# A change to a kernel

A Trainium2 kernel in raw Bass. Each change is traced through the code before it is run; then its result is given, and at the end why.

## The inputs

From the reference program:

~~~python
kernel_name = 'mk_vit_tower_cls_d1_tok_img1024_r4_9cdd1b'
~~~

The reference program's inputs, by name, type and shape:

~~~text
x: float32 [64, 3, 96, 96]
cls_tok: float32 [1, 1, 256]
L0_tok_pixel_masks: float32 [4, 1, 168, 168]
L0_tok_conv_w: float32 [256, 3, 14, 14]
L0_tok_class_emb: float32 [256]
L0_tok_la_ln_q_g: float32 [256]
L0_tok_la_ln_q_b: float32 [256]
L0_tok_la_wq: float32 [256, 256]
L0_tok_la_ln_kv_g: float32 [256]
L0_tok_la_ln_kv_b: float32 [256]
L0_tok_la_wkv: float32 [256, 512]
L0_tok_la_proj_w: float32 [256, 256]
L0_tok_la_proj_b: float32 [256]
L0_tok_ga_ln_q_g: float32 [256]
L0_tok_ga_ln_q_b: float32 [256]
L0_tok_ga_wq: float32 [256, 256]
L0_tok_ga_ln_kv_g: float32 [256]
L0_tok_ga_ln_kv_b: float32 [256]
L0_tok_ga_wkv: float32 [256, 512]
L0_tok_ga_proj_w: float32 [256, 256]
L0_tok_ga_proj_b: float32 [256]
L0_tok_mod_w: float32 [256, 256]
L0_tok_mod_b: float32 [256]
L0_attn_Wq: float32 [256, 128]
L0_attn_Wk: float32 [256, 32]
L0_attn_Wv: float32 [256, 64]
L0_attn_Wp: float32 [256, 256]
L0_attn_bp: float32 [256]
L0_ffn_gate_w: float32 [256, 8]
L0_ffn_gate_up_w: float32 [8, 256, 1024]
L0_ffn_down_w: float32 [8, 512, 256]
~~~

## The kernel

This version passes the check below. Parts that the changes do not touch are left out, as marked.

~~~python
from contextlib import ExitStack
import numpy as np
import concourse.bass as bass
import concourse.mybir as mybir
from concourse.alu_op_type import AluOpType as ALU
F32 = mybir.dt.float32
F32R = mybir.dt.float32r
ACT = mybir.ActivationFunctionType
AX = mybir.AxisListType
P = 128
B = 64
PATCH, GRID = 14, 6
KC = 3 * PATCH * PATCH
KCH = [(k * P, min(P, KC - k * P)) for k in range(-(-KC // P))]
C = 256
CC = C // P
NW = 9
TILES = 2 * NW
GT = 3
GROUPS = TILES // GT
HL, DL = 8, 32
T = 6
H, DQ, DV, KG = 16, 8, 16, 4
HS = H // 2
QW, KW, VW = H * DQ, KG * DQ, KG * DV
E, F = 8, 512
FQ = F // P
RT = 3
ROWS = RT * P
EPS = 1e-5
HI, LO = 0, 1
PRODUCTS = [(HI, HI), (HI, LO), (LO, HI)]
COL_TILES = (2, 0, 1)
# ... lines 34 to 40 stand in the diff
BLOCKS = [(0, 3), (3, 5), (5, 6)]
PAIR_AT = [0]
# ... lines 43 to 49 stand in the diff
    at, out = 0, {}
    for name, width in items:
        out[name] = (at, width)
# ... lines 53 to 59 left out
CON_W, CON_N = columns([("ident", P), ("alibi", PAIRS * HS), ("headmask", CC * HL), ("expand", C),
                        ("earlier", E * E), ("later", E * E)])
BIAS_W, BIAS_N = columns([("proj_b", C), ("mod_b", C), ("bp", C)])
FFN_A, FFN_B = CC * 2 * P, C
FFN_N = FQ * (FFN_A + FFN_B)
LNS = ["conv0", "conv1", "class", "conv2", "conv3", "red0", "conv4", "conv5", "red1",
       "pool0", "in0", "pool1", "in1", "in2", "mid0", "mid1", "mid2"]
# ... lines 67 to 73 stand in the diff
    [f"kv{i}" for i in range(1, TILES, KV_BANKS)] + ["gscore", "ctx0", "ctx2"],
    [f"kv{i}" for i in range(2, TILES, KV_BANKS)] + ["grep", "ctx1"],
    [f"kv{i}" for i in range(3, TILES, KV_BANKS)] + ["qkv0", "gproj", "wp2"],
]
SPLIT_N = max(2 * 2 * len(KCH) * GT * P + 2 * len(KCH) * C + 2 * 2 * CC * GT * P + 2 * CC * 2 * C,
              FQ * 2 * FFN_A + 2 * 2 * FQ * FFN_B + 2 * 2 * FQ * ROWS + 2 * CC * ROWS)
def tower_kernel(nc, xa, xb, conv_w, tok_w, att_w, consts, biases, rows, ffn_w, out):
    ctx = ExitStack()
    with ctx:
        def sb(name, shape, dt=F32):
            return ctx.enter_context(nc.sbuf_tensor(name, shape, dt))
        def sem(name):
            return ctx.enter_context(nc.semaphore(name))
# ... lines 87 to 105 left out
        kv_rows = sb("kv_rows", [P, 3, NW, C])
# ... lines 107 to 110 left out
        pn = sb("pn", [P, 2, NW, HL])
# ... lines 112 to 118 left out
        poolT = sb("poolT", [P, CC, 2 * P])
        clsm = sb("clsm", [P, CC])
        clsT = sb("clsT", [P, CC])
        tokT = sb("tokT", [P, CC])
# ... lines 123 to 132 left out
        lg = sb("lg", [P, RT, E])
# ... lines 134 to 141 left out
        wgt = sb("wgt", [P, RT, E])
        def carve(space, *shapes):
            at, views = 0, []
            for shape in shapes:
                n = int(np.prod(shape))
                v, at = space[:, at:at + n], at + n
                names = "abcd"[:len(shape)]
                views.append(v if len(shape) == 1 else v.rearrange(f"p ({' '.join(names)}) -> p {' '.join(names)}", **dict(zip(names, shape))))
            assert at <= space.shape[1]
            return views
        red, redb, rednorm, q_rows, redsum = carve(window[:, :], *[(2, C)] * 5)
        vprod = sb("vprod", [P, NW, C])
# ... lines 154 to 157 left out
        b_raw = ffn_raw[:, :, FQ * FFN_A:].rearrange("p s (q n) -> p s q n", q=FQ)
        xs, cws, lns, wkvs = carve(split[:, :], (2, 2, len(KCH) * GT * P), (2, len(KCH), C),
                                   (2, 2, CC * GT * P), (2, CC * 2 * C))
        aws, bws, hids, ms = carve(split[:, :], (FQ, 2, FFN_A), (2, 2, FQ * FFN_B), (2, 2 * FQ, ROWS), (2, CC, ROWS))
        (hT,) = carve(tok[:, 0:CC * 3 * C], (CC, T, 2, B))
        (qk,) = carve(vprod[:, :, :].rearrange("p n c -> p (n c)"), (PAIRS, HS * DQ))
        pv_at = [i * (i + 1) // 2 for i in range(T + 1)]
# ... lines 165 to 173 stand in the diff
        bank = [ctx.enter_context(nc.psum_tensor(f"bank{i}", [P, 512], F32)) for i in range(8)]
        def w_tok(name, *dims):
            a, n = TOK_W[name]
# ... lines 177 to 184 left out
        wqkv, wp, gate = w_att("qkv"), w_att("wp"), w_att("gate")
# ... lines 186 to 188 left out
        ident = const("ident")
# ... lines 190 to 192 left out
        filled = [sem(f"filled{i}") for i in range(8)]
# ... lines 194 to 199 left out
        hid_hi, hid_split, hid_zero = sem("hid_hi"), sem("hid_split"), sem("hid_zero")
        x_in = [sem(f"x_in{g}") for g in range(GROUPS)]
        cw_in, tok_in, att_in, con_in = sem("cw_in"), sem("tok_in"), sem("att_in"), sem("con_in")
        bias_in, ffn_in = sem("bias_in"), [sem(f"ffn_in{i}") for i in range(2)]
        init_done = sem("init_done")
        stats_done, moments_done, veps_done = sem("stats_done"), sem("moments_done"), sem("veps_done")
        rstd_done, normed_done = sem("rstd_done"), sem("normed_done")
        redb_done = sem("redb_done")
        x0_hi, x0_split = sem("x0_hi"), sem("x0_split")
        x_lo_step = sem("x_lo_step")
# ... lines 210 to 215 stand in the diff
        gexp_done, gstep = sem("gexp_done"), sem("gstep")
        tok_cols = sem("tok_cols")
        base_done, hb_done = sem("base_done"), sem("hb_done")
        att_step, aexp_done, ctx_done = sem("att_step"), sem("aexp_done"), sem("ctx_done")
        route_step, rexp_done = sem("route_step"), sem("rexp_done")
        gate_ready, up_ready, silu_done, hid_done = sem("gate_ready"), sem("up_ready"), sem("silu_done"), sem("hid_done")
        down_done, acc_done, out_done = sem("down_done"), sem("acc_done"), sem("out_done")
        def wait_free(eng, b, name):
            n = FILLS[b].index(name)
            if n:
                eng.wait_ge(drained[b], n)
        def wait_full(eng, b, name):
            eng.wait_ge(filled[b], FILLS[b].index(name) + 1)
        def wait_copied(eng, b, name):
            eng.wait_ge(drained[b], FILLS[b].index(name) + 1)
        def wait_split(eng, g):
            if g == 0:
                eng.wait_ge(x0_split, GT)
            elif g < POOL_FROM:
                eng.wait_ge(x_split, g)
            else:
                eng.wait_ge(x_split_pool, g - POOL_FROM + 1)
        def wait_normed(eng, name):
            eng.wait_ge(normed_done, LNS.index(name) + 1)
        def spread(ap, axis, n):
            ap = ap.unsqueeze(axis)
# ... lines 242 to 247 stand in the diff
            sp.dma_start(cw_raw[:, 0:4, :], conv_w[0:4 * P, :].rearrange("(k p) c -> p k c", p=P)).then_inc(cw_in, 16)
            sp.dma_start(cw_raw[0:KCH[4][1], 4, :], conv_w[4 * P:KC, :]).then_inc(cw_in, 16)
# ... lines 250 to 279 left out
        def _(pe):
# ... lines 281 to 294 left out
            def turn(b, name, pieces):
                wait_free(pe, b, name)
                for n, piece in enumerate(pieces):
                    mm = pe.transpose(bank[b][:, n * P:(n + 1) * P], piece, ident)
                mm.then_inc(filled[b], 1)
# ... lines 300 to 347 left out
            def tail_agg(wt):
                wait_free(pe, 0, f"agg{wt}")
                pe.wait_ge(vprod_step, VSTEPS * (wt + 1))
                for c in range(CC):
                    for n in range(GT):
                        mm = pe.matmul(bank[0][:, c * P:(c + 1) * P], vprod[:, n, c * P:(c + 1) * P], ident,
                                       start=(n == 0), stop=(n == GT - 1))
                mm.then_inc(filled[0], 1)
# ... lines 356 to 405 left out
            keys_values_group(5)
            def turn_in(j):
# ... lines 408 to 430 stand in the diff
                wait_free(pe, b, f"wp{j}")
                n = CTX_ORDER.index(TOKENS[j][0])
                for half in range(2):
                    mm = pe.matmul(bank[b][:, 0:C], ctxT[:, half, n:n + 2, :].rearrange("p t b -> p (t b)"), wp[:, half, :],
                                   start=(half == 0), stop=(half == 1))
                mm.then_inc(filled[b], 1)
# ... lines 437 to 439 left out
            def router(j, b):
                wait_copied(pe, b, f"mid{j}")
                n = COL_TILES.index(j)
                for c in range(CC):
                    for m, (px, pw) in enumerate(PRODUCTS):
                        mm = pe.matmul(bank[4][:, j * E:(j + 1) * E], ms[:, px, c, n * P:(n + 1) * P], gsplit[:, pw, c, :],
                                       start=(c == 0 and m == 0), stop=(c == CC - 1 and m == 2))
                return mm
            tail_agg(0)
            tail_proj(0)
            pe.wait_ge(att_in, 16)
            pe.wait_ge(tok_cols, 1)
# ... lines 452 to 464 stand in the diff
            wait_free(pe, 5, "gscore")
            for c in range(CC):
                mm = pe.matmul(bank[5][0:HL, 0:2 * P], u[:, c, :], poolT[:, c, :], start=(c == 0), stop=(c == CC - 1))
            mm.then_inc(filled[5], 1)
            wait_free(pe, 4, "gvT")
            for m in range(CC):
                for c in range(CC):
                    mm = pe.matmul(bank[4][:, m * 2 * P:(m + 1) * 2 * P], gwv[:, c, m * P:(m + 1) * P], poolT[:, c, :],
                                   start=(c == 0), stop=(c == CC - 1))
            mm.then_inc(filled[4], 1)
            turn_in(1)
            pe.wait_ge(gstep, 4)
            wait_free(pe, 6, "grep")
            a, _ = CON_W["expand"]
            for m in range(CC):
                mm = pe.matmul(bank[6][:, m * 2 * P:(m + 1) * 2 * P], con[0:HL, a + m * P:a + (m + 1) * P],
# ... lines 481 to 496 stand in the diff
            wait_free(pe, 4, "router")
            router(0, 3)
            turn_mid(2, 3)
            router(1, 2)
            router(2, 3).then_inc(filled[4], 1)
            def gate_up(q, n):
                pe.wait_ge(a_split, n + 1)
                if not (isinstance(n, int) and n < 2):
                    pe.wait_ge(silu_done, n - 1)
                    pe.wait_ge(hid_done, n - 1)
                for half, b, ready in ((0, q % 2, gate_ready), (1, 5 + q % 2, up_ready)):
                    for c in range(CC):
                        for m, (pw, px) in enumerate(PRODUCTS):
                            a = (half * CC + c) * P
                            mm = pe.matmul(bank[b][:, 0:NCOL], aws[:, q, pw, a:a + P], ms[:, px, c, FIRST:ROWS],
# ... lines 512 to 523 stand in the diff
                                           start=(q == 0 and m == 0), stop=(q == FQ - 1 and m == 2))
                mm.then_inc(down_done, 1)
# ... lines 526 to 539 stand in the diff
            gate_up(0, 0)
            gate_up(1, 1)
            for b in (4, 7):
                pe.wait_ge(drained[b], len(FILLS[b]))
            with pe.Fori(0, E // 2 - 1) as pair:
                expert_pair(pair, False)
            expert_pair(E // 2 - 1, True)
        @block.scalar
        def _(act):
# ... lines 549 to 587 left out
            def two_pieces(b, name, dst, gain, shift):
                wait_full(act, b, name)
                affine(dst[:, 0, :], bank[b][:, 0:P], gain, shift, 0)
                affine(dst[:, 1, :], bank[b][:, P:2 * P], gain, shift, 1).then_inc(drained[b], 1)
# ... lines 592 to 615 left out
            def down_hi(q):
                act.copy(bws[:, 0, HI, q * C:(q + 1) * C], b_raw[:, 0, q, :]).then_inc(b_hi, 1)
# ... lines 618 to 673 left out
            def attention_exp(k):
                act.wait_ge(att_step, ATT * k + 5)
                pairs = slice(PAIR_AT[k], PAIR_AT[k + 1])
                act.activation(p6[:, pairs, :], s6c[:, pairs, :], ACT.Exp).then_inc(aexp_done, 1)
            def context_copy(k, b):
                i0, i1 = BLOCKS[k]
                slots = [n for n, t in enumerate(CTX_ORDER) if i0 <= t < i1]
                wait_full(act, b, f"ctx{k}")
                act.copy(ctxT[:, :, slots[0]:slots[-1] + 1, :].rearrange("p s t b -> p t s b"),
                         bank[b][:, 0:len(slots) * P].rearrange("p (t s b) -> p t s b", s=2, b=B)).then_inc(drained[b], 1)
            def experts_input_hi(j, b):
                n = COL_TILES.index(j)
                wait_full(act, b, f"mid{j}")
                act.copy(ms[:, HI, :, n * P:(n + 1) * P], bank[b][:, 0:2 * P].rearrange("p (c n) -> p c n", c=CC)).then_inc(m_hi, 1)
            copy_pair("agg0", aggT)
            window_exp(1)
# ... lines 690 to 696 stand in the diff
            act.wait_ge(att_in, 16)
# ... lines 698 to 724 stand in the diff
                act.wait_ge(gate_ready, n + 1)
                act.activation(sg[:, q % 2, :], bank[q % 2][:, 0:NCOL], ACT.Silu).then_inc(silu_done, 1)
                if not (last and s == 1 and q + AHEAD_A >= FQ):
                    nxt = q + AHEAD_A >= FQ
                    slot = (s + nxt) % 2
                    loads = 16 * (pair + 1 + (s + nxt) // 2)
                    weights_hi(slot, (q + AHEAD_A) % FQ, loads if (q + AHEAD_A) % FQ == 0 else None)
                act.wait_ge(hid_done, n + 1)
                act.copy(hids[:, HI, s * FQ + q, FIRST:ROWS], hidf[:, q % 2, :]).then_inc(hid_hi, 1)
# ... lines 734 to 741 left out
        def _(pool):
            pool.wait_ge(init_done, 1)
            def reciprocal_root(name, n, parts=P):
                k = LNS.index(name)
                pool.wait_ge(veps_done, k + 1)
                pool.tensor_tensor(rstd[0:parts, k, 0:n], veps[0:parts, k, 0:n], mhalf[0:parts, 0:n], ALU.pow).then_inc(rstd_done, 1)
# ... lines 748 to 766 left out
            def patches_lo(g):
# ... lines 768 to 770 left out
                pool.tensor_tensor(xs[:, g % 2, LO, 0:n], x_raw[:, g % 2, 0:4, :].rearrange("p k n -> p (k n)"),
                                   xs[:, g % 2, HI, 0:n].bitcast(F32), ALU.subtract).then_inc(x_lo_step, 1)
# ... lines 773 to 791 stand in the diff
            window_sum(0)
            reciprocal_root("conv0", GT)
            window_sum(1)
            reciprocal_root("conv1", GT)
# ... lines 796 to 809 left out
            reciprocal_root("conv4", GT)
            window_sum(5)
            reciprocal_root("conv5", GT)
            reciprocal_root("red1", 1)
            with_proj_bias(1)
            def weights_lo(q):
# ... lines 816 to 839 stand in the diff
                                   bws[:, s, HI, q * C:(q + 1) * C].bitcast(F32), ALU.subtract).then_inc(b_split, 1)
            with pool.Fori(0, E // 2) as pair:
                for s in range(2):
                    for q in range(FQ):
                        down_lo(s, q, FQ * (2 * pair + s) + q)
        @block.vector
        def _(dve):
            def moments(name, rows, parts=P):
                k = LNS.index(name)
                for j, r in enumerate(rows):
                    ins = dve.bn_stats(stats[0:parts, j, :], r)
                ins.then_inc(stats_done, 1)
                dve.wait_ge(stats_done, k + 1)
                for j in range(len(rows)):
                    ins = dve.bn_aggr(mv[0:parts, k, j, :], stats[0:parts, j, :])
# ... lines 855 to 858 left out
            def normalise(name, rows, outs, parts=P):
                k = LNS.index(name)
                dve.wait_ge(rstd_done, k + 1)
                for j, (r, o) in enumerate(zip(rows, outs)):
                    ins = dve.tensor_scalar(o, r, mv[0:parts, k, j, 0:1], rstd[0:parts, k, j:j + 1], ALU.subtract, ALU.mult)
# ... lines 864 to 875 left out
            def window_mean(wt):
                dve.wait_ge(sum_step, NW * (wt + 1))
                moments(f"red{wt}", [red[:, wt, :]])
                normalise(f"red{wt}", [red[:, wt, :]], [rednorm[:, wt, :]])
            def window_scores(wt, k):
                ns = slice(GT * k, GT * (k + 1))
                step = SOFT * wt + 2 * k
                for i in range(NW * wt + GT * k, NW * wt + GT * (k + 1)):
                    wait_copied(dve, 4 + i % KV_BANKS, f"kv{i}")
                wait_copied(dve, 3, f"q{wt}")
                dve.tensor_tensor(keys[:, ns, :], keys[:, ns, :], spread(q_rows[:, wt, :], 1, GT), ALU.mult).then_inc(soft_step, 1)
                dve.wait_ge(soft_step, step + 1)
                dve.tensor_reduce(sc[:, wt, ns, :], keys[:, ns, :].rearrange("p n (h d) -> p n h d", h=HL), AX.X,
                                  ALU.add).then_inc(soft_step, 1)
            def score_maximum(wt):
                dve.wait_ge(soft_step, SOFT * wt + 6)
                dve.tensor_reduce(smx[:, wt, :], sc[:, wt, :, :].rearrange("p n h -> p h n"), AX.X, ALU.max).then_inc(soft_step, 1)
                dve.wait_ge(soft_step, SOFT * wt + 7)
                dve.tensor_tensor(scs[:, wt, :, :], sc[:, wt, :, :], spread(smx[:, wt, :], 1, NW), ALU.subtract).then_inc(soft_step, 1)
            def window_weights(wt):
                dve.wait_ge(exp_done, wt + 1)
                dve.tensor_reduce(ssum[:, wt, :], pr[:, wt, :, :].rearrange("p n h -> p h n"), AX.X, ALU.add).then_inc(soft_step, 1)
                dve.wait_ge(soft_step, SOFT * wt + 9)
# ... lines 899 to 916 stand in the diff
                dve.tensor_tensor(lo[:, wt, :], bank[1][:, 0:C], redb[:, wt, :], ALU.add).then_inc(drained[1], 1)
                wait_copied(dve, 1, f"proj{wt}")
                moments(f"pool{wt}", [lo[:, wt, :]])
            def pool_normalise(wt):
                normalise(f"pool{wt}", [lo[:, wt, :]], [poolnorm[:, wt, :]])
            def patch_out(wt):
                wait_full(dve, 1, f"mod{wt}")
                dve.tensor_tensor(h[:, wt, :], bank[1][:, 0:C], brow("mod_b"), ALU.add).then_inc(drained[1], 1)
                wait_copied(dve, 1, f"mod{wt}")
                moments(f"in{wt}", [h[:, wt, :]])
            def in_normalise(j):
                normalise(f"in{j}", [h[:, j, :]], [inn[:, j, :]])
# ... lines 929 to 931 left out
            def patches_lo(g):
                n = 4 * GT * P
                rest = KCH[4][1]
                if g == 0:
                    part = [xs[:, 0, k, :].rearrange("p (k n) -> p k n", k=len(KCH)) for k in (HI, LO)]
# ... lines 937 to 992 left out
            dve.tensor_tensor(gqblk[:, :, :], const("headmask").rearrange("p (c h) -> p c h", c=CC),
                              spread(gqc[:, :], 2, HL), ALU.mult).then_inc(cls_step, 1)
            group_moments(4)
            group_normalise(4)
            turned_lo(3)
            window_scores(0, 0)
# ... lines 999 to 1014 stand in the diff
                return i0, i1, slice(PAIR_AT[k], PAIR_AT[k + 1])
            def att_wait(k, n):
                dve.wait_ge(att_step, ATT * k + n)
            def att_products(k, names):
                i0, i1, pairs = block_of(k)
                for name in names:
                    wait_copied(dve, QKV[name][0], name)
                dve.tensor_tensor(qk[:, pairs, :].rearrange("p (i j) n -> p i j n", j=i1), spread(q6[:, i0:i1, :], 2, i1),
                                  spread(k6[:, 0:i1, :, :].rearrange("p t a n -> p t (a n)"), 1, i1 - i0), ALU.mult).then_inc(att_step, 1)
            def att_scores(k):
                i0, i1, pairs = block_of(k)
# ... lines 1026 to 1039 left out
            def att_weights(k):
                i0, i1, pairs = block_of(k)
                dve.wait_ge(aexp_done, k + 1)
                p = p6[:, pairs, :].rearrange("p (i j) h -> p i j h", j=i1)
                dve.tensor_reduce(d6[:, i0:i1, :], p6[:, pairs, :].rearrange("p (i j) h -> p i h j", j=i1), AX.X,
                                  ALU.add).then_inc(att_step, 1)
                att_wait(k, 6)
# ... lines 1047 to 1067 stand in the diff
                dve.tensor_tensor(acc[:, j, :], bank[b][:, 0:C], hb[:, j, :], ALU.add).then_inc(drained[b], 1)
                wait_copied(dve, b, f"wp{j}")
                moments(f"mid{j}", [acc[:, j, :]])
            def mid_normalise(j):
                normalise(f"mid{j}", [acc[:, j, :]], [midn[:, j, :]])
            def experts_input_lo(j, b):
                n = COL_TILES.index(j)
# ... lines 1075 to 1108 stand in the diff
                              gvT[:, :, :].rearrange("p c n -> p (c n)"), ALU.mult).then_inc(drained[6], 1)
            wait_copied(dve, 6, "grep")
# ... lines 1111 to 1140 stand in the diff
            experts_input_lo(2, 3)
            def weights_lo(slot, q, n):
                dve.wait_ge(a_hi, n + 1)
                dve.tensor_tensor(aws[:, q, LO, :], a_raw[:, slot, q, :], aws[:, q, HI, :].bitcast(F32),
                                  ALU.subtract).then_inc(a_split, 1)
            def down_hi(s, q):
                dve.tensor_copy(bws[:, s, HI, q * C:(q + 1) * C], b_raw[:, s, q, :]).then_inc(b_hi, 1)
            wait_full(dve, 4, "router")
# ... lines 1149 to 1157 stand in the diff
            dve.tensor_tensor(ge2[:, :, :, :].rearrange(pairs), ge[:, :, :, :].rearrange(pairs),
                              spread(const("earlier"), 1, RT), ALU.mult).then_inc(route_step, 1)
            dve.tensor_tensor(gt2[:, :, :, :].rearrange(pairs), gt[:, :, :, :].rearrange(pairs),
                              spread(const("later"), 1, RT), ALU.mult).then_inc(route_step, 1)
            dve.wait_ge(route_step, 6)
            dve.tensor_tensor(both[:, :, :, :], ge2[:, :, :, :], gt2[:, :, :, :], ALU.add).then_inc(route_step, 1)
# ... lines 1164 to 1167 left out
            dve.wait_ge(route_step, 9)
            dve.wait_ge(rexp_done, 1)
            dve.tensor_tensor(rtop[:, :, :], rexp[:, :, :], top[:, :, :], ALU.mult).then_inc(route_step, 1)
            dve.wait_ge(route_step, 10)
            dve.tensor_reduce(rsum[:, :], rtop[:, :, :], AX.X, ALU.add).then_inc(route_step, 1)
            dve.wait_ge(route_step, 11)
# ... lines 1174 to 1207 stand in the diff
def kernel(x, cls_tok, L0_tok_pixel_masks, L0_tok_conv_w, L0_tok_class_emb, L0_tok_la_ln_q_g, L0_tok_la_ln_q_b,
           L0_tok_la_wq, L0_tok_la_ln_kv_g, L0_tok_la_ln_kv_b, L0_tok_la_wkv, L0_tok_la_proj_w, L0_tok_la_proj_b,
           L0_tok_ga_ln_q_g, L0_tok_ga_ln_q_b, L0_tok_ga_wq, L0_tok_ga_ln_kv_g, L0_tok_ga_ln_kv_b, L0_tok_ga_wkv,
# ... lines 1211 to 1266 left out
~~~

## The check

Each version is built for the chip and then run in the instruction-level simulator with its race detector on. The run must end, and the outputs must be finite and agree with the reference within bounds. A version can fail by a data race, a semaphore race, a deadlock, NaN or inf, wrong values, a read of memory that it has not written, or a refusal by the build. The simulator fills memory that was never written with NaN and refuses most reads of bytes that still belong to an earlier tile.

## Change 1, to the kernel above

~~~diff
--- before.py
+++ after.py
@@ -34,7 +34,7 @@
 FIRST = B - 2
 NCOL = 3 * P - FIRST
 SOFT = 11
-VSTEPS = 2 * (NW // GT) - 1
+VSTEPS = 4
 POOL_FROM = 3
 AHEAD_A, AHEAD_B = 3, 2
 TOKENS = [(1, 2), (3, 4), (0, 5)]
@@ -43,7 +43,7 @@
 for _i0, _i1 in BLOCKS:
     PAIR_AT.append(PAIR_AT[-1] + (_i1 - _i0) * _i1)
 PAIRS = PAIR_AT[-1]
-ATT = 9
+ATT = 8
 CTX_ORDER = (1, 2, 0, 5, 3, 4)
 QKV = {"qkv_cls": (4, (0,)), "qkv0": (7, (1, 2)), "qkv1": (3, (3, 4)), "qkv_pool": (4, (5,))}
 def columns(items):
@@ -67,7 +67,7 @@
 KV_BANKS = 4
 FILLS = [
     [f"conv{i}" for i in range(0, TILES, 2)] + ["agg0", "lo0", "agg1", "in0", "lo1", "in1", "in2"],
-    [f"conv{i}" for i in range(1, TILES, 2)] + ["proj0", "mod0", "proj1", "in0", "mod1", "in1", "in2"],
+    [f"conv{i}" for i in range(1, TILES, 2)] + ["proj0", "mod0", "in0", "proj1", "mod1", "in1", "in2"],
     ["turn0", "turn1", "turn2", "redT0", "turn3", "turn4", "turn5", "redT1", "poolT0", "poolT1", "wp0", "wp1", "mid1"],
     ["turn0", "turn1", "clsT", "turn2", "gq", "q0", "turn3", "u", "turn4", "turn5", "q1", "qkv1", "mid0", "mid2"],
     [f"kv{i}" for i in range(0, TILES, KV_BANKS)] + ["qkv_cls", "gvT", "qkv_pool", "router"],
@@ -165,9 +165,9 @@
         pv, gatt = carve(window[:, :], (pv_at[T], HS * DV), (4, B))
         inn, hb, acc, midn, ctxT, h = carve(pe_rows[:, :, :, :].rearrange("p w n c -> p (w n c)"),
                                             (RT, C), (RT, C), (RT, C), (RT, C), (2, T, B), (RT, C))
-        q6, k6, v6, s6, s6b, s6c, p6, ctx6, gsub = carve(
+        q6, k6, v6, s6, s6b, s6c, p6, ctx5, gsub = carve(
             kv_rows[:, 1:3, :, :].rearrange("p w n c -> p (w n c)"), (T, HS * DQ), (T, 2, KW), (T, 2, VW),
-            *[(PAIRS, HS)] * 4, (T, HS * DV), (4, B))
+            *[(PAIRS, HS)] * 4, (HS * DV,), (4, B))
         gvT, gprod, ge, gt, ge2, gt2, both, gexp = carve(keys.rearrange("p n c -> p (n c)"),
                                                    (CC, 2 * P), (CC, 2 * P), *[(RT, E, E)] * 5, (4, B))
         sg, hidf = carve(normed[:, :, :, :].rearrange("p s j c -> p (s j c)"), (2, NCOL), (2, NCOL))
@@ -210,6 +210,8 @@
         x_split_pool = sem("x_split_pool")
         sum_step = sem("sum_step")
         vprod_step = sem("vprod_step")
+        third_done = sem("third_done")
+        pool_values, dve_values = sem("pool_values"), sem("dve_values")
         soft_step = sem("soft_step")
         exp_done = sem("exp_done")
         cls_step = sem("cls_step")
@@ -242,6 +244,19 @@
             shape = list(ap.shape)
             shape[axis] = n
             return ap.broadcast_to(shape)
+        def value_product(eng, wt, k):
+            ns = slice(GT * k, GT * (k + 1))
+            return eng.tensor_tensor(vprod[:, ns, :].rearrange("p n (h d) -> p (n h) d", h=HL),
+                                     kv_rows[:, 1 + wt, ns, :].rearrange("p n (h d) -> p (n h) d", h=HL),
+                                     spread(pn[:, wt, ns, :].rearrange("p n h -> p (n h)"), 2, DL), ALU.mult)
+        def value_sum(eng, k):
+            return eng.tensor_tensor(vprod[:, 0:GT, :], vprod[:, 0:GT, :], vprod[:, GT * k:GT * (k + 1), :], ALU.add)
+        def token_values(eng, i):
+            (k, i0, i1), = [(k, *ends) for k, ends in enumerate(BLOCKS) if ends[0] <= i < ends[1]]
+            x = PAIR_AT[k] + (i - i0) * i1
+            return eng.tensor_tensor(pv[:, pv_at[i]:pv_at[i + 1], :].rearrange("p j (h e) -> p j h e", e=DV),
+                                     v6[:, 0:i + 1, :, :].rearrange("p j a (g e) -> p j (a g) e", e=DV),
+                                     spread(p6[:, x:x + i + 1, :], 3, DV), ALU.mult)
         block = ctx.enter_context(nc.Block())
         @block.sync
         def _(sp):
@@ -408,23 +423,28 @@
                 wait_normed(pe, f"in{j}")
                 for c in range(CC):
                     turn(c, f"in{j}", [inn[:, j, c * P:(c + 1) * P]])
-            def qkv(name):
+            def qkv(name, part=None):
                 b, tokens = QKV[name]
                 wait_free(pe, b, name)
                 w = QW + KW + VW
                 for n, t in enumerate(tokens):
-                    for c in range(CC):
-                        mm = pe.matmul(bank[b][:, n * w:(n + 1) * w], hT[:, c, t, :, :].rearrange("p s b -> p (s b)"),
-                                       wqkv[:, c, :], start=(c == 0), stop=(c == CC - 1))
-                mm.then_inc(filled[b], 1)
-            def tile_qkv(j, name):
+                    if part in (None, n):
+                        for c in range(CC):
+                            mm = pe.matmul(bank[b][:, n * w:(n + 1) * w], hT[:, c, t, :, :].rearrange("p s b -> p (s b)"),
+                                           wqkv[:, c, :], start=(c == 0), stop=(c == CC - 1))
+                if part in (None, len(tokens) - 1):
+                    mm.then_inc(filled[b], 1)
+            def tile_qkv(j, name, part=None):
                 for c in range(CC):
                     wait_copied(pe, c, f"in{j}")
-                qkv(name)
+                qkv(name, part)
             def turn_context(k, b):
                 i0, i1 = BLOCKS[k]
-                pe.wait_ge(ctx_done, k + 1)
-                turn(b, f"ctx{k}", [ctx6[:, t, :] for t in CTX_ORDER if i0 <= t < i1])
+                wait_free(pe, b, f"ctx{k}")
+                for n, t in enumerate([t for t in CTX_ORDER if i0 <= t < i1]):
+                    for j in range(t + 1):
+                        mm = pe.matmul(bank[b][:, n * P:(n + 1) * P], pv[:, pv_at[t] + j, :], ident, start=(j == 0), stop=(j == t))
+                mm.then_inc(filled[b], 1)
             def out_proj(j, b, copied):
                 for cb, name in copied:
                     wait_copied(pe, cb, name)
@@ -452,13 +472,14 @@
             qkv("qkv_cls")
             tail_lo(0)
             tail_mod(0)
+            tail_agg(1)
             tail_pool(0)
-            tail_agg(1)
+            turn_in(0)
             tail_proj(1)
-            turn_in(0)
+            tile_qkv(0, "qkv0", 0)
             tail_lo(1)
             tail_mod(1)
-            tile_qkv(0, "qkv0")
+            tile_qkv(0, "qkv0", 1)
             tail_pool(1)
             wait_copied(pe, 2, "poolT1")
             wait_copied(pe, 3, "u")
@@ -481,16 +502,20 @@
                                gatt[0:HL, :, :].rearrange("h w b -> h (w b)"), start=True, stop=True)
             mm.then_inc(filled[6], 1)
             tile_qkv(1, "qkv1")
+            pe.wait_ge(pool_values, BLOCKS[0][1])
+            turn_context(0, 5)
             pe.wait_ge(gstep, 5)
             two_chunk(7, "gproj", gaggT, gproj)
-            turn_context(0, 5)
             out_proj(0, 2, [(5, "ctx0")])
             turn_in(2)
             tile_qkv(2, "qkv_pool")
             turn_mid(0, 3)
+            pe.wait_ge(pool_values, BLOCKS[0][1] + 1)
+            pe.wait_ge(dve_values, 1)
             turn_context(1, 6)
             out_proj(1, 2, [(6, "ctx1")])
-            turn_context(2, 5)
+            pe.wait_ge(ctx_done, 1)
+            turn(5, "ctx2", [ctx5])
             out_proj(2, 7, [(5, "ctx2")])
             turn_mid(1, 2)
             pe.wait_ge(gate_split, 1)
@@ -512,12 +537,13 @@
                                            start=(c == 0 and m == 0), stop=(c == CC - 1 and m == 2))
                     mm.then_inc(ready, 1)
             def down(s, e):
-                pe.wait_ge(hid_split, FQ * (e + 1))
                 pe.wait_ge(b_split, FQ * (e + 1))
                 pe.wait_ge(acc_done, RT * (e + 1))
                 for j, b in ((0, 7), (1, 7), (2, 4)):
                     a = COL_TILES.index(j) * P
                     for q in range(FQ):
+                        if j == 0:
+                            pe.wait_ge(hid_split, FQ * e + q + 1)
                         for m, (px, pw) in enumerate(PRODUCTS):
                             mm = pe.matmul(bank[b][:, (j % 2) * C:(j % 2 + 1) * C], hids[:, px, s * FQ + q, a:a + P],
                                            bws[:, s, pw, q * C:(q + 1) * C],
@@ -526,14 +552,12 @@
             def expert_pair(pair, last):
                 for s in range(2):
                     e = 2 * pair + s
-                    more = not (last and s == 1)
                     for q in range(2, FQ):
                         gate_up(q, FQ * e + q)
-                    if more:
-                        gate_up(0, FQ * (e + 1))
+                    if not (last and s == 1):
+                        for q in range(2):
+                            gate_up(q, FQ * (e + 1) + q)
                     down(s, e)
-                    if more:
-                        gate_up(1, FQ * (e + 1) + 1)
             for b in (0, 1, 5, 6):
                 pe.wait_ge(drained[b], len(FILLS[b]))
             pe.wait_ge(hid_zero, 1)
@@ -690,7 +714,6 @@
             qkv_copy("qkv_cls")
             copy_pair("lo0", loT)
             weights_hi(0, 1, None)
-            two_pieces(2, "poolT0", poolT[:, :, 0:P], "gkv_g", "gkv_b")
             weights_hi(0, 2, None)
             down_hi(0)
             down_hi(1)
@@ -698,27 +721,28 @@
             act.copy(gsplit[:, HI, :, :], gate).then_inc(gate_hi, 1)
             copy_pair("agg1", aggT)
             hT_copy(0)
+            two_pieces(2, "poolT0", poolT[:, :, 0:P], "gkv_g", "gkv_b")
             copy_pair("lo1", loT)
             qkv_copy("qkv0")
             two_pieces(2, "poolT1", poolT[:, :, P:2 * P], "gkv_g", "gkv_b")
+            attention_exp(0)
             wait_copied(act, 5, "gscore")
             act.activation(gexp[0:HL, :, :], gsub[0:HL, :, :], ACT.Exp).then_inc(gexp_done, 1)
             wait_full(act, 4, "gvT")
             act.copy(gvT[:, :, :].rearrange("p c n -> p (c n)"), bank[4][:, :]).then_inc(drained[4], 1)
             hT_copy(1)
-            attention_exp(0)
             qkv_copy("qkv1")
             context_copy(0, 5)
+            attention_exp(1)
             hT_copy(2)
-            attention_exp(1)
             qkv_copy("qkv_pool")
             experts_input_hi(0, 3)
+            context_copy(1, 6)
             attention_exp(2)
-            context_copy(1, 6)
             context_copy(2, 5)
             experts_input_hi(1, 2)
             experts_input_hi(2, 3)
-            act.wait_ge(route_step, 3)
+            act.wait_ge(route_step, 2)
             act.activation(rexp[:, :, :], lsub[:, :, :], ACT.Exp).then_inc(rexp_done, 1)
             def chunk(e, s, q, pair, last):
                 n = FQ * e + q
@@ -773,19 +797,25 @@
                 pool.wait_ge(x_lo_step, g - POOL_FROM + 1)
                 pool.tensor_tensor(xs[0:rest, g % 2, LO, n:], x_raw[0:rest, g % 2, 4, :],
                                    xs[0:rest, g % 2, HI, n:].bitcast(F32), ALU.subtract).then_inc(x_split_pool, 1)
-            def weighted_values(wt):
-                pool.wait_ge(soft_step, SOFT * (wt + 1))
-                for k in range(NW // GT):
-                    ns = slice(GT * k, GT * (k + 1))
-                    for i in range(NW * wt + GT * k, NW * wt + GT * (k + 1)):
-                        wait_copied(pool, 4 + i % KV_BANKS, f"kv{i}")
-                    pool.tensor_tensor(vprod[:, ns, :].rearrange("p n (h d) -> p (n h) d", h=HL),
-                                       kv_rows[:, 1 + wt, ns, :].rearrange("p n (h d) -> p (n h) d", h=HL),
-                                       spread(pn[:, wt, ns, :].rearrange("p n h -> p (n h)"), 2, DL), ALU.mult).then_inc(vprod_step, 1)
-                for k in range(1, NW // GT):
-                    pool.wait_ge(vprod_step, VSTEPS * wt + NW // GT + k - 1)
-                    pool.tensor_tensor(vprod[:, 0:GT, :], vprod[:, 0:GT, :], vprod[:, GT * k:GT * (k + 1), :],
-                                       ALU.add).then_inc(vprod_step, 1)
+            def wait_values(wt, k):
+                for i in range(NW * wt + GT * k, NW * wt + GT * (k + 1)):
+                    wait_copied(pool, 4 + i % KV_BANKS, f"kv{i}")
+            def first_tile_values():
+                pool.wait_ge(soft_step, SOFT)
+                for k in range(2):
+                    wait_values(0, k)
+                    value_product(pool, 0, k).then_inc(vprod_step, 1)
+                pool.wait_ge(vprod_step, 2)
+                value_sum(pool, 1).then_inc(vprod_step, 1)
+                pool.wait_ge(vprod_step, 3)
+                pool.wait_ge(third_done, 1)
+                value_sum(pool, 2).then_inc(vprod_step, 1)
+            def second_tile_third():
+                pool.wait_ge(soft_step, 2 * SOFT)
+                wait_values(1, 2)
+                value_product(pool, 1, 2).then_inc(third_done, 1)
+            def values(i):
+                token_values(pool, i).then_inc(pool_values, 1)
             def out_bias(j, b, name):
                 wait_copied(pool, b, name)
                 pool.tensor_tensor(hb[:, j, :], h[:, j, :], brow("bp"), ALU.add).then_inc(hb_done, 1)
@@ -816,24 +846,31 @@
                 pool.wait_ge(a_hi, q + 1)
                 pool.tensor_tensor(aws[:, q, LO, :], a_raw[:, 0, q, :], aws[:, q, HI, :].bitcast(F32),
                                    ALU.subtract).then_inc(a_split, 1)
-            weighted_values(0)
+            first_tile_values()
             weights_lo(0)
             reciprocal_root("pool0", 1)
+            second_tile_third()
+            reciprocal_root("in0", 1)
+            out_bias(0, 1, "mod0")
             wait_full(pool, 4 + (TILES - 1) % KV_BANKS, f"kv{TILES - 1}")
             pool.memset(hids[:, :, :, 0:FIRST].bitcast(F32), 0.0).then_inc(hid_zero, 1)
-            reciprocal_root("in0", 1)
-            out_bias(0, 1, "mod0")
             weights_lo(1)
             reciprocal_root("pool1", 1)
             reciprocal_root("in1", 1)
             out_bias(1, 1, "mod1")
+            pool.wait_ge(att_step, ATT)
+            for t in (1, 2, 0):
+                values(t)
             weights_lo(2)
             pool.wait_ge(gate_hi, 1)
             pool.tensor_tensor(gsplit[:, LO, :, :], gate, gsplit[:, HI, :, :].bitcast(F32), ALU.subtract).then_inc(gate_split, 1)
             reciprocal_root("in2", 1)
+            pool.wait_ge(att_step, 2 * ATT)
+            values(3)
+            reciprocal_root("mid0", 1)
             out_bias(2, 7, "gproj")
-            for j in range(RT):
-                reciprocal_root(f"mid{j}", 1)
+            reciprocal_root("mid1", 1)
+            reciprocal_root("mid2", 1)
             def down_lo(s, q, n):
                 pool.wait_ge(b_hi, n + 1)
                 pool.tensor_tensor(bws[:, s, LO, q * C:(q + 1) * C], b_raw[:, s, q, :],
@@ -899,18 +936,16 @@
                 dve.reciprocal(srec[:, wt, :], ssum[:, wt, :]).then_inc(soft_step, 1)
                 dve.wait_ge(soft_step, SOFT * wt + 10)
                 dve.tensor_tensor(pn[:, wt, :, :], pr[:, wt, :, :], spread(srec[:, wt, :], 1, NW), ALU.mult).then_inc(soft_step, 1)
-            def weighted_values(wt):
-                dve.wait_ge(soft_step, SOFT * (wt + 1))
+            def second_tile_products():
+                dve.wait_ge(soft_step, 2 * SOFT)
                 wait_full(dve, 0, "agg0")
-                for k in range(NW // GT):
-                    ns = slice(GT * k, GT * (k + 1))
-                    dve.tensor_tensor(vprod[:, ns, :].rearrange("p n (h d) -> p (n h) d", h=HL),
-                                      kv_rows[:, 1 + wt, ns, :].rearrange("p n (h d) -> p (n h) d", h=HL),
-                                      spread(pn[:, wt, ns, :].rearrange("p n h -> p (n h)"), 2, DL), ALU.mult).then_inc(vprod_step, 1)
-                for k in range(1, NW // GT):
-                    dve.wait_ge(vprod_step, VSTEPS * wt + NW // GT + k - 1)
-                    dve.tensor_tensor(vprod[:, 0:GT, :], vprod[:, 0:GT, :], vprod[:, GT * k:GT * (k + 1), :],
-                                      ALU.add).then_inc(vprod_step, 1)
+                for k in range(2):
+                    value_product(dve, 1, k).then_inc(vprod_step, 1)
+            def second_tile_sum(k):
+                dve.wait_ge(vprod_step, VSTEPS + 1 + k)
+                if k == 2:
+                    dve.wait_ge(third_done, 2)
+                value_sum(dve, k).then_inc(vprod_step, 1)
             def local_out(wt):
                 wait_full(dve, 1, f"proj{wt}")
                 dve.wait_ge(redb_done, wt + 1)
@@ -999,16 +1034,20 @@
             window_scores(0, 1)
             wait_full(dve, 3, "u")
             dve.tensor_copy(u[:, :, :].rearrange("p c h -> p (c h)"), bank[3][:, 0:CC * HL]).then_inc(drained[3], 1)
-            window_scores(0, 2)
-            score_maximum(0)
             group_moments(5)
             group_normalise(5)
             turned_lo(4)
+            window_scores(0, 2)
+            score_maximum(0)
+            window_mean(1)
             window_weights(0)
-            window_mean(1)
             turned_lo(5)
-            for k in range(NW // GT):
-                window_scores(1, k)
+            value_product(dve, 0, 2).then_inc(third_done, 1)
+            window_scores(1, 0)
+            window_scores(1, 1)
+            wait_full(dve, 3, "q1")
+            dve.tensor_copy(hT[:, :, 0, :, :].rearrange("p c s b -> p c (s b)"), spread(tokT[:, :], 2, P)).then_inc(tok_cols, 1)
+            window_scores(1, 2)
             score_maximum(1)
             def block_of(k):
                 i0, i1 = BLOCKS[k]
@@ -1047,21 +1086,8 @@
                 dve.reciprocal(r6[:, i0:i1, :], d6[:, i0:i1, :]).then_inc(att_step, 1)
                 att_wait(k, 7)
                 dve.tensor_tensor(p, p, spread(r6[:, i0:i1, :], 2, i1), ALU.mult).then_inc(att_step, 1)
-            def att_values(k):
-                i0, i1, _ = block_of(k)
-                att_wait(k, 8)
-                vh = v6[:, :, :, :].rearrange("p j a (g e) -> p j (a g) e", e=DV)
-                for i in range(i0, i1):
-                    x = PAIR_AT[k] + (i - i0) * i1
-                    ins = dve.tensor_tensor(pv[:, pv_at[i]:pv_at[i + 1], :].rearrange("p j (h e) -> p j h e", e=DV), vh[:, 0:i + 1, :, :],
-                                            spread(p6[:, x:x + i + 1, :], 3, DV), ALU.mult)
-                ins.then_inc(att_step, 1)
-            def att_context(k):
-                i0, i1, _ = block_of(k)
-                att_wait(k, 9)
-                for i in range(i0, i1):
-                    ins = dve.tensor_reduce(ctx6[:, i, :], pv[:, pv_at[i]:pv_at[i + 1], :].rearrange("p j n -> p n j"), AX.X, ALU.add)
-                ins.then_inc(ctx_done, 1)
+            def values(i):
+                token_values(dve, i).then_inc(dve_values, 1)
             def residual(j, b):
                 wait_full(dve, b, f"wp{j}")
                 dve.wait_ge(hb_done, j + 1)
@@ -1075,34 +1101,36 @@
                 dve.wait_ge(m_hi, j + 1)
                 dve.tensor_tensor(ms[:, LO, :, n * P:(n + 1) * P], bank[b][:, 0:2 * P].rearrange("p (c n) -> p c n", c=CC),
                                   ms[:, HI, :, n * P:(n + 1) * P].bitcast(F32), ALU.subtract).then_inc(drained[b], 1)
-            wait_full(dve, 3, "q1")
-            dve.tensor_copy(hT[:, :, 0, :, :].rearrange("p c s b -> p c (s b)"), spread(tokT[:, :], 2, P)).then_inc(tok_cols, 1)
             dve.wait_ge(bias_in, 64)
+            local_out(0)
             window_weights(1)
-            local_out(0)
-            weighted_values(1)
+            second_tile_products()
+            patch_out(0)
+            second_tile_sum(1)
+            in_normalise(0)
+            second_tile_sum(2)
             pool_normalise(0)
-            patch_out(0)
-            in_normalise(0)
             local_out(1)
             pool_normalise(1)
             patch_out(1)
             in_normalise(1)
+            wait_full(dve, 0, "agg1")
+            att_products(0, ("qkv_cls", "qkv0"))
+            att_scores(0)
             gs = bank[5][0:HL, 0:2 * P]
             wait_full(dve, 5, "gscore")
             dve.tensor_reduce(gm[:, :], gs.rearrange("h (w b) -> h b w", w=4), AX.X, ALU.max).then_inc(gstep, 1)
             dve.wait_ge(gstep, 1)
             dve.tensor_tensor(gsub[0:HL, :, :], gs.rearrange("h (w b) -> h w b", w=4), spread(gm[:, :], 1, 4),
                               ALU.subtract).then_inc(drained[5], 1)
-            wait_full(dve, 0, "agg1")
-            att_products(0, ("qkv_cls", "qkv0"))
+            att_weights(0)
             dve.wait_ge(gexp_done, 1)
             dve.tensor_reduce(gsum[:, :], gexp[0:HL, :, :].rearrange("h w b -> h b w"), AX.X, ALU.add).then_inc(gstep, 1)
             dve.wait_ge(gstep, 2)
             dve.reciprocal(grec[:, :], gsum[:, :]).then_inc(gstep, 1)
             dve.wait_ge(gstep, 3)
             dve.tensor_tensor(gatt[0:HL, :, :], gexp[0:HL, :, :], spread(grec[:, :], 1, 4), ALU.mult).then_inc(gstep, 1)
-            att_scores(0)
+            att_products(1, ("qkv1",))
             wait_copied(dve, 4, "gvT")
             wait_full(dve, 6, "grep")
             dve.tensor_tensor(gprod[:, :, :].rearrange("p c n -> p (c n)"), bank[6][:, :],
@@ -1111,30 +1139,28 @@
             dve.wait_ge(init_done, 2)
             dve.tensor_reduce(gaggT[:, :, B:P], gprod[:, :, :].rearrange("p c (w b) -> p c b w", w=4), AX.X,
                               ALU.add).then_inc(gstep, 1)
-            att_weights(0)
-            att_values(0)
-            att_context(0)
+            att_scores(1)
             wait_full(dve, 7, "gproj")
             dve.wait_ge(base_done, 1)
             dve.tensor_tensor(h[:, 2, :], bank[7][:, 0:C], base[:, :], ALU.add).then_inc(drained[7], 1)
             wait_copied(dve, 7, "gproj")
             moments("in2", [h[:, 2, :]])
-            att_products(1, ("qkv1",))
+            att_weights(1)
             in_normalise(2)
-            att_scores(1)
+            att_wait(1, 8)
+            values(4)
             residual(0, 2)
-            att_weights(1)
             mid_normalise(0)
-            att_values(1)
             att_products(2, ("qkv_pool",))
             att_scores(2)
-            att_context(1)
+            residual(1, 2)
             att_weights(2)
-            att_values(2)
-            att_context(2)
+            att_wait(2, 8)
+            values(5)
+            dve.wait_ge(dve_values, 2)
+            dve.tensor_reduce(ctx5[:, :], pv[:, pv_at[5]:pv_at[6], :].rearrange("p j n -> p n j"), AX.X, ALU.add).then_inc(ctx_done, 1)
+            mid_normalise(1)
             experts_input_lo(0, 3)
-            residual(1, 2)
-            mid_normalise(1)
             residual(2, 7)
             experts_input_lo(1, 2)
             mid_normalise(2)
@@ -1149,9 +1175,38 @@
             dve.tensor_copy(lg[:, :, :].rearrange("p r e -> p (r e)"), bank[4][:, 0:RT * E]).then_inc(drained[4], 1)
             wait_copied(dve, 4, "router")
             dve.tensor_reduce(rmax[:, :], lg[:, :, :], AX.X, ALU.max).then_inc(route_step, 1)
-            dve.tensor_tensor(ge[:, :, :, :], spread(lg[:, :, :], 2, E), spread(lg[:, :, :], 3, E), ALU.is_ge).then_inc(route_step, 1)
             dve.wait_ge(route_step, 1)
             dve.tensor_tensor(lsub[:, :, :], lg[:, :, :], spread(rmax[:, :], 2, E), ALU.subtract).then_inc(route_step, 1)
+            def accumulate(e):
+                dve.wait_ge(down_done, e + 1)
+                dve.wait_ge(acc_done, RT * (e + 1))
+                for j, b in ((0, 7), (1, 7), (2, 4)):
+                    scale = wgt[:, j, e:e + 1] if isinstance(e, int) else wgt[:, j, bass.ds(e, 1)]
+                    dve.scalar_tensor_tensor(acc[:, j, :], bank[b][:, (j % 2) * C:(j % 2 + 1) * C], scale,
+                                             acc[:, j, :], ALU.mult, ALU.add).then_inc(acc_done, 1)
+            def chunk(e, s, q, pair, last):
+                n = FQ * e + q
+                dve.wait_ge(silu_done, n + 1)
+                dve.wait_ge(up_ready, n + 1)
+                dve.tensor_tensor(hidf[:, q % 2, :], bank[5 + q % 2][:, 0:NCOL], sg[:, q % 2, :], ALU.mult).then_inc(hid_done, 1)
+                if not (last and s == 1 and q + AHEAD_A >= FQ):
+                    weights_lo((s + (q + AHEAD_A >= FQ)) % 2, (q + AHEAD_A) % FQ, n + AHEAD_A)
+                if not (last and s == 1 and q + AHEAD_B >= FQ):
+                    down_hi((s + (q + AHEAD_B >= FQ)) % 2, (q + AHEAD_B) % FQ)
+                dve.wait_ge(hid_hi, n + 1)
+                dve.tensor_tensor(hids[:, LO, s * FQ + q, FIRST:ROWS], hidf[:, q % 2, :],
+                                  hids[:, HI, s * FQ + q, FIRST:ROWS].bitcast(F32), ALU.subtract).then_inc(hid_split, 1)
+            def expert_pair(pair, last):
+                for s in range(2):
+                    e = 2 * pair + s
+                    for q in range(2, FQ):
+                        chunk(e, s, q, pair, last)
+                    if not (last and s == 1):
+                        for q in range(2):
+                            chunk(e + 1, 1 - s, q, pair + s, last)
+                    accumulate(e)
+            chunk(0, 0, 0, 0, False)
+            dve.tensor_tensor(ge[:, :, :, :], spread(lg[:, :, :], 2, E), spread(lg[:, :, :], 3, E), ALU.is_ge).then_inc(route_step, 1)
             dve.tensor_tensor(gt[:, :, :, :], spread(lg[:, :, :], 2, E), spread(lg[:, :, :], 3, E), ALU.is_gt).then_inc(route_step, 1)
             dve.wait_ge(route_step, 4)
             pairs = "p r e f -> p r (e f)"
@@ -1174,34 +1229,7 @@
             dve.reciprocal(rrec[:, :], rsum[:, :]).then_inc(route_step, 1)
             dve.wait_ge(route_step, 12)
             dve.tensor_tensor(wgt[:, :, :], rtop[:, :, :], spread(rrec[:, :], 2, E), ALU.mult).then_inc(acc_done, RT)
-            def accumulate(e):
-                dve.wait_ge(down_done, e + 1)
-                dve.wait_ge(acc_done, RT * (e + 1))
-                for j, b in ((0, 7), (1, 7), (2, 4)):
-                    scale = wgt[:, j, e:e + 1] if isinstance(e, int) else wgt[:, j, bass.ds(e, 1)]
-                    dve.scalar_tensor_tensor(acc[:, j, :], bank[b][:, (j % 2) * C:(j % 2 + 1) * C], scale,
-                                             acc[:, j, :], ALU.mult, ALU.add).then_inc(acc_done, 1)
-            def chunk(e, s, q, pair, last):
-                n = FQ * e + q
-                dve.wait_ge(silu_done, n + 1)
-                dve.wait_ge(up_ready, n + 1)
-                dve.tensor_tensor(hidf[:, q % 2, :], bank[5 + q % 2][:, 0:NCOL], sg[:, q % 2, :], ALU.mult).then_inc(hid_done, 1)
-                if not (last and s == 1 and q + AHEAD_A >= FQ):
-                    weights_lo((s + (q + AHEAD_A >= FQ)) % 2, (q + AHEAD_A) % FQ, n + AHEAD_A)
-                if not (last and s == 1 and q + AHEAD_B >= FQ):
-                    down_hi((s + (q + AHEAD_B >= FQ)) % 2, (q + AHEAD_B) % FQ)
-                dve.wait_ge(hid_hi, n + 1)
-                dve.tensor_tensor(hids[:, LO, s * FQ + q, FIRST:ROWS], hidf[:, q % 2, :],
-                                  hids[:, HI, s * FQ + q, FIRST:ROWS].bitcast(F32), ALU.subtract).then_inc(hid_split, 1)
-            def expert_pair(pair, last):
-                for s in range(2):
-                    e = 2 * pair + s
-                    for q in range(1, FQ):
-                        chunk(e, s, q, pair, last)
-                    if not (last and s == 1):
-                        chunk(e + 1, 1 - s, 0, pair + s, last)
-                    accumulate(e)
-            chunk(0, 0, 0, 0, False)
+            chunk(0, 0, 1, 0, False)
             with dve.Fori(0, E // 2 - 1) as pair:
                 expert_pair(pair, False)
             expert_pair(E // 2 - 1, True)
~~~

### Trace

1. Hunks in order.
- VSTEPS 5→4 and ATT 9→8.
- FILLS[1] becomes proj0, mod0, in0, proj1, mod1. `ctx6` shrinks to `ctx5`.
- New semaphores are `third_done`, `pool_values` and `dve_values`; new helpers are `value_product`, `value_sum` and `token_values`.
- PE: `qkv` takes a part, `turn_context` sums `pv` through ident, the tail order moves, `turn_context(0)` moves up, `down` waits on `hid_split` per q, and two `gate_up` calls precede `down`.
- ACT: poolT0, the attention exps and the context copies move; `route_step` is awaited at 2.
- Pool: values are split between engines, the memset and roots are reordered, and token values are added.
- DVE: products and sums for window tile 1, a new tail order, values 4 and 5, router steps around `chunk(0, ...)`, and the chunk loop from q=2.

2. VSTEPS. For tile 0, Pool makes 2 products (1, 2), sum 1 (3) and sum 2 (4). For tile 1, DVE makes 2 products (5, 6), sum 1 waits 4+1+1=6 and gives 7, and sum 2 waits 7 and gives 8. `tail_agg` waits 4 and 8, so the counts match. The third product is gated by `third_done` 1 and 2, and 2 can come only after Pool's `second_tile_third`. DVE's overwrite of `vprod[:, 0:6]` follows `wait_full(dve, 0, "agg0")`.

3. `value_product(dve, 0, 2)` reads `pn[:, 0, 6:9]`, written by the last instruction of `window_weights(0)` with `soft_step` 11. No printed wait on 11 lies between them; only `turned_lo(5)` does, whose body is left out. The Trainium skill's Vector engine page says the drain does not make a same-engine read-after-write safe, yet one intervening Vector op removed the stale read in measurement. Whether the detector finds an ordering here stays open.

4. Bank fills. On PE, bank 0 gets agg0, lo0, agg1, in0, lo1. Bank 1 gets proj0, mod0, in0, proj1, mod1. Both match FILLS. ACT drains lo0, agg1, in0, lo1 in that order, and DVE drains proj0, mod0, proj1, mod1. Counts agree.

5. Counted LayerNorms. `wait_normed` is `eng.wait_ge(normed_done, LNS.index(name) + 1)`. LNS reads ... conv0, conv1, class, conv2, conv3, red0, conv4, conv5, red1, pool0, in0, pool1, in1, and is not in the diff. Indices are pool0=9 and in0=10, so the waits are 10 and 11. One increment per `normalise` must therefore come in LNS order. The old DVE tail had `pool_normalise(0)`, `patch_out(0)`, `in_normalise(0)`.

6. The new tail is `local_out(0)`, `window_weights(1)`, `second_tile_products()`, `patch_out(0)`, `second_tile_sum(1)`, `in_normalise(0)`, `second_tile_sum(2)`, `pool_normalise(0)`. Moments still run pool0 then in0, and Pool's roots run pool0 then in0, so `stats_done` and `rstd_done` stay in order. The normalise calls do not: `in_normalise(0)` waits `rstd_done` 11, writes `inn[:, 0, :]` and brings `normed_done` from 9 to 10. `pool_normalise(0)` waits `rstd_done` 10, already met, writes `poolnorm[:, 0, :]` and brings it to 11.

7. Who consumes count 10? PE runs `tail_mod(0)`, `tail_agg(1)`, `tail_pool(0)`, `turn_in(0)`. The body of `tail_pool` is left out; `turn_in` waits by name, and `tail_pool` has to fetch poolnorm under "pool0". That wait is met at 10, by inn's write. Does anything else order it? `tail_agg(1)` waits `vprod_step` 8, posted by `second_tile_sum(2)`, the instruction just before `pool_normalise(0)`. Bank 2's `wait_free` for poolT0 waits only for redT1, much earlier. `turn_in(0)` waits 11, but comes after `tail_pool(0)`. So the transpose of `poolnorm[:, 0, :]` on TensorE and its write on VectorE are unordered. The matmuls of `tail_agg(1)` take some time, so the values could come out right, but no edge exists.

8. Remaining norms: `local_out(1)`, `pool_normalise(1)`, `patch_out(1)`, `in_normalise(1)` are in order. Then in2, mid0, mid1, mid2 are in order. Conv5 precedes red1, also in LNS order.

9. Aliases. q6, k6 and v6 take 384+384+768=1536 elements in kv_rows plane 1; ACT's copy into them follows `copy_pair("agg0")`, hence `vprod_step` 4. p6 ends at 1536+800=2336, ctx5 at 2464 and gsub at 2720, rows 0 and 1 of plane 2, while Pool's third product reads rows 6 to 8. DVE's own products are behind by then through the vprod waits.

10. Attention. `att_weights` ends at step 8. Pool waits 8 for tokens 1, 2, 0 and 16 for token 3. PE waits `pool_values` 3, then 4 with `dve_values` 1. DVE waits 16 or 24 before values 4 or 5, then `dve_values` 2 before the ctx5 reduce. The sum over j with ident starts at j=0 and ends at j=t; each P-column group closes before the next starts, as a shared bank needs. Pool touches SBUF only.

11. A cycle? `attention_exp(0)` needs att_step 5, which needs qkv0, copied just before on ACT; DVE reaches it before gscore. `att_products(1)` needs the copy of qkv1, which needs `hT_copy(1)`; PE makes grep earlier and does not wait for gprod. `context_copy(0)` needs Pool's three values, after `att_weights(0)`. None closes a cycle.

12. Router: rmax 1, lsub 2, ge 3, gt 4. ACT's wait on 2 is lsub. `chunk(0,0,0)` needs ACT's silu, which follows Exp at 2, so no deadlock.

13. Experts. PE's `gate_up(1, 5)` waits `silu_done` and `hid_done` 4, chunk 3. DVE's chunk (e+1, 1) writes hids slot 1-s after `accumulate(e-1)`, so `down(e-1)` has finished reading. `down` waits FQ*e+q+1 for j=0 (1 to 4 at e=0), and j=1, 2 follow after all four. Last expert: no extra chunks on either side.

14. Forecast: the first fault is steps 5 to 7, where in0's increment meets the count for pool0. It is missing an ordering on every schedule, provided `tail_pool` waits by its LNS name. Increments all come from VectorE in a fixed order, so this is a memory race on `poolnorm` between TensorE and VectorE, not an ambiguous semaphore. Step 3 would be the same class.

Verdict before the run: it fails with a data race (chance of passing: 9 in 100).

### Result

The version failed with a data race.

~~~text
RaceCondition: Single-core race (core 0)
READ(pn) without proper synchronization with prior op WRITE(pn) which is DVE instruction #112, but this READ is only synchronized with DVE instructions through #111.
Prior Instruction I-2065 : DVE TensorTensor wait:S[soft_step]>=10 out=[dt.float32@pn_set:[[144, 128], [1, 72]]] in=[dt.float32@pr_set:[[144, 128], [1, 72]], dt.float32@srec_set:[[16, 128], [0, 9], [1, 8]]] op=AluOpType.mult  update:S[soft_step]++1
Current Instruction I-2070 : DVE TensorTensor out=[dt.float32@vprod_set+1536:[[2304, 128], [1, 768]]] in=[dt.float32@kv_rows_set+3840:[[6912, 128], [1, 768]], dt.float32@pn_set+48:[[144, 128], [1, 24], [0, 32]]] op=AluOpType.mult  update:S[third_done]++1
~~~

## Trying a fix

Step 3 found it. I-2065, DVE instruction #112, is the `pn` multiply of `window_weights(0)`. I-2070, `value_product(dve, 0, 2)`, reads `pn_set+48` but is synchronised only through #111; `SOFT` is the missing count. Steps 5 to 7's `normed_done` inversion is mended too.

~~~diff
--- before.py
+++ after.py
@@ -1043,4 +1043,5 @@
             window_weights(0)
             turned_lo(5)
+            dve.wait_ge(soft_step, SOFT)
             value_product(dve, 0, 2).then_inc(third_done, 1)
             window_scores(1, 0)
@@ -1108,7 +1109,7 @@
             patch_out(0)
             second_tile_sum(1)
-            in_normalise(0)
             second_tile_sum(2)
             pool_normalise(0)
+            in_normalise(0)
             local_out(1)
             pool_normalise(1)
~~~

Tile 0 posts six score steps, two for the maximum and three for the weights, so 11 is reached exactly by the `pn` write and the wait cannot hang. `pool_normalise(0)` now brings `normed_done` to 10 and `in_normalise(0)` to 11, as `LNS` asks. `second_tile_sum(2)` needs nothing from inn, and Pool's third product precedes its in0 root. The remaining risk is a further ordering fault in the many moved lines or an alias declared in a left-out line. Chance of passing: 72 in 100.

The patched version passed the check.

The run confirms that the patched version passes; it was not run on a chip. The wait cures the `pn` fault. The reorder had no run of its own, and its need rests on the left-out `tail_pool`. It gives up `in_normalise(0)` before `second_tile_sum(2)`; moving `pool_normalise(0)` up to stand just before `in_normalise(0)` would also restore the `LNS` order. The rest of the change stands.

## Why change 1 failed

The message shows the rule: issue order on VectorE does not order a read after a write; a wait or an explicit drain must cover the write, the wait by the write's own increment or by one ordered after it. Before the change, Pool ran all of tile 0's products behind `pool.wait_ge(soft_step, SOFT * (wt + 1))`.

By the Vector engine page, one intervening Vector op removed the stale read in measurement. `turned_lo(5)` stands between, its body left out, so harm on a chip is unclear.

The trace in hindsight. The trace forecast a data race but named another one as the first. Step 3 had the reported pair and left it open; the result settles that doubt.

Step 14 is false where it says "the first fault is steps 5 to 7": the pair of step 3 is met before any tail code.

The `normed_done` finding recounts correctly: `in_normalise(0)` makes 10, and "pool0" needs 10. It rested on the left-out `tail_pool`, so that race is likely, and no run showed it. The patched version does not have it: `pool_normalise(0)` again precedes `in_normalise(0)`, so count 10 belongs to `poolnorm`.

To carry over. When part of a product moves to the engine that computes its operand, list the waits of the block it left and check that in the new place some wait still covers the operand's last write, by its own increment or by one ordered after it, even on one queue.
